# A change to a kernel

A Trainium2 kernel in Tile for eight cores. Each change is traced through the code before it is run; then its result is given, and at the end why.

## The inputs

From the reference program:

~~~python
kernel_name = 'mk_seq_postln_d1_jaxref_r8_3b742f'
~~~

The reference program's inputs, by name, type and shape, before any split over the cores:

~~~text
L0_attn_x: bfloat16 [2, 1024, 128]
L0_attn_W_q: bfloat16 [128, 128]
L0_attn_W_k: bfloat16 [128, 128]
L0_attn_W_v: bfloat16 [128, 128]
L0_attn_W_o: bfloat16 [128, 128]
L0_attn_gn_weight: bfloat16 [128]
L0_attn_gn_bias: bfloat16 [128]
L0_ffn_gate_w: bfloat16 [8, 128]
L0_ffn_expert_bias: bfloat16 [8]
L0_ffn_w1: bfloat16 [8, 128, 352]
L0_ffn_w2: bfloat16 [8, 352, 128]
L0_ffn_w3: bfloat16 [8, 128, 352]
~~~

## The kernel

This version passes the check below.

~~~python
import numpy as np
import ml_dtypes
import concourse.bass as bass
from concourse import mybir
from concourse.replica_groups import CoreAddress, get_dma_mask_from_physical, logical_to_physical_core_id
BF = mybir.dt.bfloat16
F32 = mybir.dt.float32
ALU = mybir.AluOpType
ACTF = mybir.ActivationFunctionType
AX = mybir.AxisListType
H, DH, D, E, HID = 16, 8, 128, 8, 352
G8 = [list(range(8))]
def input_shard_spec():
    return {"L0_attn_x": ("core_a", ("core_b", "hbm"), None)}
def _pack(parts):
    cols, off, pos = [], {}, 0
    for name, a in parts:
        b = np.ascontiguousarray(a).view(np.uint16).reshape(128, -1)
        off[name] = (pos, b.shape[1], a.dtype == np.float32)
        pos += b.shape[1]
        cols.append(b)
    return np.ascontiguousarray(np.concatenate(cols, axis=1)).view(np.float32), off
def _consts():
    bf, f4 = ml_dtypes.bfloat16, np.float32
    gam = np.array([1.0 - 2.0 ** (-5.0 - i) for i in range(H)], dtype=np.float64)
    lg = np.log(gam)
    ch = np.arange(D)
    hh = ch // DH
    bm = (hh[:, None] == hh[None, :]).astype(np.float64)
    cm = np.eye(D) - 1.0 / D
    t = np.arange(256)
    dq = np.exp(lg[hh][:, None] * t[None, :])
    qm = ((ch[:, None] % 32) // 8 == np.arange(4)[None, :]).astype(np.float64)
    s = np.arange(128)
    dk = np.exp(-lg[None, None, :] * (s[:, None, None] + 128.0 * np.arange(2)[None, :, None]))
    wt = np.zeros((D, 8, 8))
    for p in range(8):
        for r in range(8):
            if r // 4 == p // 4 and r < p:
                wt[:, p, r] = np.exp(lg[hh] * 256.0 * (p - r))
    ss = np.arange(128) % 64
    cau = (np.arange(64)[None, :] >= ss[:, None]).astype(np.float64)
    t1 = _pack([("dk", dk.reshape(128, 32).astype(f4)), ("qm", qm.astype(f4)), ("dq", dq.astype(bf)), ("bm", bm.astype(bf))])
    t2 = _pack([("wt", wt.reshape(128, 64).astype(f4)), ("gm", (bm / 8192.0).astype(f4)), ("cau", cau.astype(bf)), ("cm", cm.astype(bf))])
    return t1, t2
def bc(ap, axis, n):
    a = ap.unsqueeze(axis)
    sh = list(a.shape)
    sh[axis] = n
    return a.to_broadcast(sh)
def kernel(tc, ins, outs):
    nc = tc.nc
    V, S, P, T, SP = nc.vector, nc.scalar, nc.gpsimd, nc.tensor, nc.sync
    ET = mybir.EngineType
    out = outs[0]
    (t1_np, o1), (t2_np, o2) = _consts()
    t1_d = nc.inline_tensor(t1_np, name="t1_tab")
    t2_d = nc.inline_tensor(t2_np, name="t2_tab")
    x = ins["L0_attn_x"].rearrange("b t c -> (b t) c")
    with tc.sbuf_pool(name="sb", bufs=1) as sb, tc.psum_pool(name="ps", bufs=1) as ps:
        def st(shape, dt, name):
            return sb.tile(shape, dt, name=name)
        def bank(tag, name, shape=(128, 512), dt=F32):
            return ps.tile(list(shape), dt, name=name, tag=tag)
        ug = st([128, 8, 8], F32, "ug")
        stall = st([128, 8, 4], F32, "stall")
        ev = [[nc.dram_tensor(f"ev{i}{h}", [4, 128, 128], BF) for h in range(2)] for i in range(2)]
        evs = [[e[:, :, :] for e in p] for p in ev]
        with tc.collective(replica_groups=G8, shared_outs=[ug[:], stall[:], *evs[0], *evs[1]], sems=6) as cc, \
                tc.manual_schedule(engines={ET.PE, ET.Activation, ET.DVE, ET.SP}):
            sems = cc.sems
            S.preload_act_table_set("natural_log_exp_and_others")
            pidv = V.partition_id()
            xs0 = st([128, 2, 128], BF, "xs0")
            SP.dma_start(out=xs0[:], in_=x.rearrange("(i p) c -> p i c", p=128))
            wr = {k: st([128, 128], BF, "w" + k) for k in "qkvo"}
            t1 = st([128, t1_np.shape[1]], F32, "t1")
            t2 = st([128, t2_np.shape[1]], F32, "t2")
            def tab(tile, off, name):
                p, n, f = off[name]
                a = tile[:, p // 2:(p + n) // 2]
                return a if f else a.bitcast(BF)
            SP.dma_start(out=wr["k"][:], in_=ins["L0_attn_W_k"][:, :])
            SP.dma_start(out=wr["v"][:], in_=ins["L0_attn_W_v"][:, :])
            SP.dma_start(out=t1[:], in_=t1_d[:, :])
            SP.dma_start(out=wr["q"][:], in_=ins["L0_attn_W_q"][:, :])
            SP.dma_start(out=t2[:], in_=t2_d[:, :])
            SP.dma_start(out=wr["o"][:], in_=ins["L0_attn_W_o"][:, :])
            w1 = st([128, 8, HID], BF, "w1")
            w3 = st([128, 8, HID], BF, "w3")
            w2a = st([128, 8, 256], BF, "w2a")
            w2b = st([96, 8, 128], BF, "w2b")
            w1s, w3s, w2 = ins["L0_ffn_w1"].rearrange("e c h -> c e h"), ins["L0_ffn_w3"].rearrange("e c h -> c e h"), ins["L0_ffn_w2"]
            gw = st([8, 128], BF, "gw")
            gn = st([128, 2], BF, "gn")
            eb = st([128, 8], BF, "eb")
            SP.dma_start(out=gw[:], in_=ins["L0_ffn_gate_w"][:, :])
            SP.dma_start(out=gn[:, 0:1], in_=ins["L0_attn_gn_weight"][:].unsqueeze(1))
            SP.dma_start(out=gn[:, 1:2], in_=ins["L0_attn_gn_bias"][:].unsqueeze(1))
            SP.dma_start(out=eb[:], in_=ins["L0_ffn_expert_bias"][:].partition_broadcast(128))
            dk = tab(t1, o1, "dk").rearrange("p (c h) -> p c h", c=2)
            qm, dq, bm = (tab(t1, o1, n) for n in ("qm", "dq", "bm"))
            wtall, gmat, cau, cmat = (tab(t2, o2, n) for n in ("wt", "gm", "cau", "cm"))
            idt = st([128, 128], BF, "idt")
            ident = idt[:]
            P.memset(ident, 1.0)
            P.affine_select(out=ident, in_=ident, compare_op=ALU.is_equal, fill=0.0, base=0, pattern=[[-1, 128]], channel_multiplier=1)
            v4 = st([128, 2, 4, 4, 32], BF, "v4")
            V.memset(v4[:], 0.0)
            epsv = st([128, 2], F32, "epsv")
            V.memset(epsv[:, 0:1], 1e-5 * 1024)
            V.memset(epsv[:, 1:2], 0.0)
            epst = st([128, 1], F32, "epst")
            V.memset(epst[:], 1e-5)
            mh = st([128, 1], F32, "mh")
            V.memset(mh[:], -0.5)
            on = st([128, 128], BF, "on")
            V.memset(on[:], 1.0)
            tpx = bank("b0", "tpx", (128, 2, 128), BF)
            for i in range(2):
                T.transpose(tpx[:, i, :], xs0[:, i, :], ident)
            xT = st([128, 256], BF, "xT")
            V.tensor_copy(xT[:], tpx[:].rearrange("p i c -> p (i c)"))
            wT = {k: st([128, 128], BF, "wT" + k) for k in "kvq"}
            def wtrans(k, tag):
                tpw = bank(tag, "tp" + k, (128, 128), BF)
                T.transpose(tpw[:], wr[k][:], ident)
                return tpw
            tpk = wtrans("k", "b1")
            S.activation(wT["k"][:], tpk[:], ACTF.Copy)
            tpv = wtrans("v", "b2")
            S.activation(wT["v"][:], tpv[:], ACTF.Copy)
            Kp = bank("b1", "Kp", (128, 2, 128))
            Vp = bank("b2", "Vp", (128, 2, 128))
            for dst, k, i in ((Kp, "k", 0), (Kp, "k", 1), (Vp, "v", 0), (None, "q", 0), (Vp, "v", 1)):
                if dst is None:
                    tpq = wtrans("q", "b6")
                else:
                    T.matmul(dst[:, i, :], xT[:, 128 * i:128 * i + 128], wT[k][:], start=True, stop=True)
            kd = st([128, 2, 128], BF, "kd")
            vb = st([128, 2, 128], BF, "vb")
            V.tensor_tensor(kd[:].rearrange("p c (h d) -> p (c h) d", h=H), Kp[:].rearrange("p c (h d) -> p (c h) d", h=H),
                            bc(dk.rearrange("p c h -> p (c h)"), 2, DH), ALU.mult)
            V.tensor_copy(wT["q"][:], tpq[:])
            S.activation(vb[:], Vp[:], ACTF.Copy, scale=float(8.0 ** -0.5))
            for j in range(4):
                P.tensor_copy(v4[:, :, :, j, 8 * j:8 * j + 8], vb[:].rearrange("p c (g r) -> p c g r", g=4)[:, :, :, 8 * j:8 * j + 8])
            tk = bank("b3", "tk", (128, 2, 128), BF)
            for i in range(2):
                T.transpose(tk[:, i, :], kd[:, i, :], ident)
            qp = bank("b5", "qp", (128, 256))
            T.matmul(qp[:], wT["q"][:], xT[:], start=True, stop=True)
            up3 = bank("b7", "up3", (128, 128))
            T.matmul(up3[:], kd[:, 0, :], vb[:, 0, :], start=True, stop=False)
            T.matmul(up3[:], kd[:, 1, :], vb[:, 1, :], start=False, stop=True)
            up = bank("b0", "up", (128, 3, 128))
            T.matmul(up[:, 1, :], kd[:, 0, :], vb[:, 0, :], start=True, stop=True)
            T.matmul(up[:, 2, :], kd[:, 0, :], vb[:, 0, :], start=True, stop=False)
            T.matmul(up[:, 2, :], kd[0:64, 1, :], vb[0:64, 1, :], start=False, stop=True)
            T.matmul(up[:, 0, :], kd[0:64, 0, :], vb[0:64, 0, :], start=True, stop=True)
            gT = st([128, 8], BF, "gT")
            gtp = bank("b6", "gtp", (128, 8), BF)
            T.transpose(gtp[:], gw[:], ident[0:8, 0:8])
            kT = st([128, 256], BF, "kT")
            S.activation(kT[:], tk[:].rearrange("p i c -> p (i c)"), ACTF.Copy)
            qd = st([128, 256], BF, "qd")
            V.tensor_tensor(qd[:], qp[:], dq, ALU.mult)
            qe = st([128, 4, 256], BF, "qe")
            S.activation(qe[:, 3, :], qd[:], ACTF.Copy, scale=qm[:, 3:4])
            for j in (0, 1, 2):
                V.tensor_scalar(qe[:, j, :], qd[:], qm[:, j:j + 1], None, op0=ALU.mult)
            um = st([128, 128], F32, "um")
            V.tensor_tensor(um[:], up3[:], bm, ALU.mult)
            uc = st([128, 8], F32, "uc")
            V.tensor_reduce(uc[:], um[:].rearrange("p (h d) -> p d h", h=H), AX.X, ALU.add)
            n0 = cc.remote_dma_broadcast_einops(ug[:], uc[:], remote_sem=sems[0], repeat="R p f -> S p R f")
            V.memset(w1[:, 0, 0:1], 0.0)
            SP.dma_start(out=w1[:, 0:4, :], in_=w1s[:, 0:4, :])
            SP.dma_start(out=w3[:, 0:4, :], in_=w3s[:, 0:4, :])
            upr = st([128, 3, 128], BF, "upr")
            cs = st([128, 3, 128], BF, "cs")
            S.activation(upr[:], up[:], ACTF.Copy)
            P.tensor_tensor(cs[:], upr[:], bc(bm, 1, 3), ALU.mult)
            S.activation(gT[:], gtp[:], ACTF.Copy)
            pg = [bank(f"b{1 + g}", f"pg{g}", (128, 2, 4, 64)) for g in range(4)]
            pb = [st([128, 2, 4, 64], BF, f"pb{g}") for g in range(4)]
            pr = [st([128, 2, 4, 64], BF, f"pr{g}") for g in range(3)]
            for c in range(2):
                for g in range(4):
                    for hf in range(2):
                        o = 128 * c + 64 * hf
                        T.matmul(pg[g][64 * hf:64 * hf + 64, c], kT[32 * g:32 * g + 32, o:o + 64], qe[32 * g:32 * g + 32, :, o:o + 64],
                                 start=True, stop=True, tile_position=(32 * g, 64 * hf))
            def pmask(g, src, eng=V):
                eng.tensor_tensor(pb[g][:].rearrange("p c j t -> p (c j) t"), src[:].rearrange("p c j t -> p (c j) t"), bc(cau, 1, 8), ALU.mult)
            rx = st([128, 144], BF, "rx")
            P.tensor_copy(rx[:, 0:128], cmat)
            cgp = bank("b7", "cgp", (128, 8))
            T.matmul(cgp[:], cmat, gT[:], start=True, stop=True)
            for n_, g in enumerate((2, 3, 1)):
                S.activation(pr[n_][:], pg[g][:], ACTF.Copy)
                if n_ == 0:
                    S.activation(rx[:, 128:136], cgp[:], ACTF.Copy)
            pmask(0, pg[0])
            pmask(2, pr[0], P)
            cc.wait_inc(sems[0], n0, acquire=[ug[:]])
            sw = st([128, 8, 8], F32, "sw")
            V.tensor_tensor(sw[:], ug[:], bc(wtall[:, bass.ds(pidv * 8, 8)], 2, 8), ALU.mult)
            V.tensor_tensor(rx[:, 136:144], cgp[:], rx[:, 128:136], ALU.subtract)
            s0 = st([128, 8], F32, "s0")
            V.tensor_reduce(s0[:], sw[:].rearrange("p r d -> p d r"), AX.X, ALU.add)
            sbk = st([128, 16, 8], BF, "sbk")
            V.tensor_tensor(sbk[:], bm.rearrange("p (h d) -> p h d", h=H), bc(s0[:], 1, H), ALU.mult)
            pmask(3, pr[1])
            pmask(1, pr[2])
            y = [bank(f"b{5 + hf}", f"y{hf}", (128, 2, 64)) for hf in range(2)]
            qdv = qd[:].rearrange("p (c f t) -> p c f t", c=2, f=2)
            def ymm(gs):
                for c in range(2):
                    for j in range(4):
                        for g in gs:
                            for hf in range(2):
                                T.matmul(y[hf][32 * g:32 * g + 32, c, :], v4[64 * hf:64 * hf + 64, c, g, j, :], pb[g][64 * hf:64 * hf + 64, c, j, :],
                                         start=False, stop=(c == 1 and j == 3), skip_group_check=True, tile_position=(64 * hf, 32 * g))
            for hf in range(2):
                T.matmul(y[hf][:], sbk[:].rearrange("p h d -> p (h d)"), qdv[:, :, hf, :], start=True, stop=False, skip_group_check=True)
            T.matmul(y[0][:, 1, :], cs[:, 1, :], qdv[:, 1, 0, :], start=False, stop=False, skip_group_check=True)
            T.matmul(y[1][:, 0, :], cs[:, 0, :], qdv[:, 0, 1, :], start=False, stop=False, skip_group_check=True)
            T.matmul(y[1][:, 1, :], cs[:, 2, :], qdv[:, 1, 1, :], start=False, stop=False, skip_group_check=True)
            wo = bank("b0", "wo", (128, 136))
            T.matmul(wo[:, 128:136], wr["o"][:], rx[:, 136:144], start=True, stop=False, skip_group_check=True)
            T.matmul(wo[:], wr["o"][:], rx[:, 0:136], start=False, stop=True, skip_group_check=True)
            ymm((0, 1, 2, 3))
            woc = st([128, 144], BF, "woc")
            wog = st([128, 144], BF, "wog")
            S.activation(woc[:, 0:136], wo[:], ACTF.Copy)
            gnb = st([128, 128], BF, "gnb")
            V.tensor_scalar(gnb[:], on[:], gn[:, 1:2], None, op0=ALU.mult)
            sg = st([128, 4], F32, "sg")
            ysb = st([128, 2, 2, 64], BF, "ysb")
            jk = st([128, 2, 64], BF, "jk")
            jk1 = st([128, 2, 64], BF, "jk1")
            S.activation(ysb[:, :, 0, :], y[0][:], ACTF.Copy, accum_out=sg[:, 2:3])
            S.activation(jk[:], y[0][:], ACTF.Square, accum_out=sg[:, 0:1])
            V.tensor_scalar(ysb[:, :, 1, :], y[1][:], 1.0, None, op0=ALU.mult, op1=ALU.add, accum_out=sg[:, 3:4])
            V.scalar_tensor_tensor(jk1[:], y[1][:], 1.0, ysb[:, :, 1, :], op0=ALU.mult, op1=ALU.mult, accum_out=sg[:, 1:2])
            n1 = cc.remote_dma_broadcast_einops(stall[:], sg[:], remote_sem=sems[1], repeat="R p f -> S p R f")
            V.tensor_tensor(woc[:, 136:144], wo[:, 128:136], woc[:, 128:136], ALU.subtract)
            V.tensor_scalar(wog[:, 0:136], wo[:], gn[:, 0:1], None, op0=ALU.mult)
            V.scalar_tensor_tensor(wog[:, 136:144], wo[:, 128:136], gn[:, 0:1], wog[:, 128:136], op0=ALU.mult, op1=ALU.subtract)
            mv = bank("b3", "mv", (128, 2))
            T.matmul(mv[:], gmat, epsv[:], start=True, stop=False)
            R = [bank(f"b{1 + i}", f"R{i}", (128, 128)) for i in range(2)]
            lgt = bank("b4", "lgt", (128, 2, 8))
            def racc(lhs, rhs, first=False, last=False):
                for i in (1, 0):
                    T.matmul(R[i][:], lhs(i), rhs[:, 0:128], start=first, stop=last, skip_group_check=True)
                for i in range(2):
                    T.matmul(lgt[:, i, :], lhs(i), rhs[:, 136:144], start=(first and i == 0), stop=False, skip_group_check=True)
                    T.matmul(lgt[:, i, :], lhs(i), rhs[:, 128:136], start=False, stop=last, skip_group_check=True)
            racc(lambda i: xT[:, 128 * i:128 * i + 128], rx, first=True)
            cc.wait_inc(sems[1], n1, acquire=[stall[:]])
            red = st([128, 2], F32, "red")
            V.tensor_reduce(red[:], stall[:, bass.ds((pidv // 4) * 4, 4), :].rearrange("p r (f a) -> p f r a", f=2), AX.XY, ALU.add)
            V.memset(w2a[:, 0, 0:1], 0.0)
            SP.dma_start(out=w2a[:], in_=w2[:, 0:256, :].rearrange("e (p k) d -> p e (k d)", k=2))
            SP.dma_start(out=w1[:, 4:8, :], in_=w1s[:, 4:8, :])
            SP.dma_start(out=w3[:, 4:8, :], in_=w3s[:, 4:8, :])
            SP.dma_start(out=w2b[:], in_=w2[:, 256:352, :].rearrange("e p d -> p e d"))
            T.matmul(mv[:], gmat, red[:], start=False, stop=True)
            racc(lambda i: gnb[:], woc)
            warm = bank("b7", "warm", (128, 512))
            def heat(n):
                for _ in range(n):
                    T.matmul(warm[:, 0:128], idt[:], on[:], start=True, stop=True, skip_group_check=True)
            heat(6)
            nv = st([128, 1], F32, "nv")
            V.tensor_scalar(nv[:], mv[:, 1:2], mv[:, 1:2], mv[:, 0:1], op0=ALU.mult, op1=ALU.subtract)
            lv = st([128, 1], F32, "lv")
            rs_ = st([128, 1], F32, "rs_")
            S.activation(lv[:], nv[:], ACTF.Ln, scale=-1.0)
            S.activation(rs_[:], lv[:], ACTF.Exp, scale=-0.5)
            yn = st([128, 256], BF, "yn")
            V.tensor_scalar(yn[:], ysb[:].rearrange("p c f t -> p (c f t)"), mv[:, 1:2], rs_[:], op0=ALU.subtract, op1=ALU.mult)
            racc(lambda i: yn[:, 128 * i:128 * i + 128], wog, last=True)
            heat(13)
            ssq = st([128, 4], F32, "ssq")
            jk2 = st([128, 128], BF, "jk2")
            b6r = st([128, 6], F32, "b6r")
            mx = st([128, 2], F32, "mx")
            le = st([128, 2, 8], F32, "le")
            ex = st([128, 2, 8], F32, "ex")
            den = st([128, 2], F32, "den")
            S.activation(jk2[:], R[0][:], ACTF.Square, scale=float(128.0 ** -0.5), accum_out=ssq[:, 3:4])
            V.bn_stats(b6r[:], R[1][:])
            V.tensor_reduce(mx[:], lgt[:], AX.X, ALU.max)
            V.bn_aggr(ssq[:, 1:3], b6r[:])
            V.tensor_tensor(le[:], lgt[:], bc(mx[:], 2, 8), ALU.subtract)
            lss = st([128, 2], F32, "lss")
            rstd = st([128, 2], F32, "rstd")
            S.activation(lss[:], ssq[:, 2:4], ACTF.Ln, bias=epst[:])
            S.activation(rstd[:], lss[:], ACTF.Exp, scale=-0.5)
            for i in range(2):
                S.activation(ex[:, i, :], le[:, i, :], ACTF.Exp, scale=rstd[:, 1 - i:2 - i], accum_out=den[:, i:i + 1])
            S.preload_act_table(ACTF.Silu)
            bi = st([128, 2, 8], F32, "bi")
            m8 = st([128, 2, 8], F32, "m8")
            sx = st([128, 2, 8], F32, "sx")
            cf = st([128, 2, 8], F32, "cf")
            fac = st([128, 2], F32, "fac")
            x2 = st([128, 2, 128], BF, "x2")
            dg = st([128, 2, 8, 128], BF, "dg")
            xe = st([128, 2, 8, 128], BF, "xe")
            def resid(i):
                V.tensor_scalar(x2[:, i, :], R[i][:], rstd[:, 1 - i:2 - i], None, op0=ALU.mult)
            resid(0)
            x2t = bank("b6", "x2t", (128, 128), BF)
            T.transpose(x2t[:], x2[:, 0, :], ident)
            heat(4)
            xt2 = st([128, 128], BF, "xt2")
            cb = st([128, 8], BF, "cb")
            def route_steps(i):
                yield V.scalar_tensor_tensor(bi[:, i, :], eb[:], den[:, i:i + 1], ex[:, i, :], op0=ALU.mult, op1=ALU.add)
                yield V.reciprocal(fac[:, i:i + 1], den[:, i:i + 1])
                yield V.max(m8[:, i, :], bi[:, i, :])
                yield V.tensor_scalar(sx[:, i, :], ex[:, i, :], fac[:, i:i + 1], None, op0=ALU.mult)
                yield V.scalar_tensor_tensor(cf[:, i, :], bi[:, i, :], m8[:, i, 1:2], sx[:, i, :], op0=ALU.is_ge, op1=ALU.mult)
            def diag(i, e, eng=V):
                eng.tensor_scalar(dg[:, i, e, :], ident, cf[:, i, e:e + 1], None, op0=ALU.mult)
            held = []
            def evac(eng):
                i, a, b, xp = held.pop(0)
                if eng is S:
                    S.activation(xe[:, i, a:b, :], xp[:], ACTF.Copy)
                else:
                    eng.tensor_copy(xe[:, i, a:b, :], xp[:])
            def expand(i, a, b, tag, eng=S):
                xp = bank(tag, "xp", (128, b - a, 128))
                T.matmul(xp[:], x2[:, i, :], dg[:, i, a:b, :], start=True, stop=True)
                held.append((i, a, b, xp))
                if eng is not None:
                    evac(eng)
            steps = route_steps(0)
            for _ in range(4):
                next(steps)
            V.tensor_copy(xt2[:], x2t[:])
            V.scalar_tensor_tensor(cb[:], bi[:, 0, :], m8[:, 0, 1:2], sx[:, 0, :], op0=ALU.is_ge, op1=ALU.mult)
            list(steps)
            for a, b, tag in ((0, 1, "b5"), (1, 2, "b6"), (2, 4, "b0")):
                bp = bank(tag, "bp", (128, b - a, 128))
                for e in range(a, b):
                    T.matmul(bp[:, e - a, :], cb[:, e:e + 1].to_broadcast([128, 128]), ident, start=True, stop=True)
                V.tensor_tensor(xe[:, 0, a:b, :], bp[:], bc(xt2[:], 1, b - a), ALU.mult)
            S.activation(x2[:, 1, :], R[1][:], ACTF.Copy, scale=rstd[:, 0:1])
            for e in (4, 5):
                diag(0, e)
            for e in (6, 7):
                diag(0, e, P)
            O = [bank("b7", "O0", (128, 128)), bank("b0", "O1", (128, 128))]
            nblk = 0
            pend = []
            later = []
            def drain(p):
                i, blk, w, hh, last = p
                for m, (e, k) in enumerate(blk):
                    wd = w2b[:, e, :] if k == 2 else w2a[:, e, 128 * k:128 * k + 128]
                    T.matmul(O[i][:], hh[0:w, m, :], wd, start=False, stop=(last and m == len(blk) - 1))
                if last:
                    stats2(i)
            ln2 = {}
            def stats2(i):
                b6 = st([128, 6], F32, f"b6_{i}")
                b2 = st([128, 2], F32, f"b2_{i}")
                r2 = st([128, 2], F32, f"r2_{i}")
                V.bn_stats(b6[:], O[i][:])
                ln2[i] = (b6, b2, r2)
                if i:
                    aggr2(i)
            def aggr2(i):
                b6, b2, r2 = ln2[i]
                V.bn_aggr(b2[:], b6[:])
                if i == 0:
                    P.tensor_scalar(r2[:, 0:1], b2[:, 1:2], 1e-5, None, op0=ALU.add)
                    P.tensor_tensor(r2[:, 1:2], r2[:, 0:1], mh[:], ALU.pow)
                    P.tensor_scalar(r2[:, 0:1], b2[:, 0:1], r2[:, 1:2], -1.0, op0=ALU.mult, op1=ALU.mult)
                else:
                    S.activation(r2[:, 1:2], b2[:, 1:2], ACTF.Abs_reciprocal_sqrt, bias=epst[:])
            def send(i):
                _, b2, r2 = ln2[i]
                fo = st([128, 128], BF, f"fo{i}")
                if i == 0:
                    S.activation(fo[:], O[i][:], ACTF.Identity, scale=r2[:, 1:2], bias=r2[:, 0:1])
                else:
                    oc = st([128, 128], F32, "oc")
                    V.tensor_scalar(oc[:], O[i][:], b2[:, 0:1], None, op0=ALU.subtract)
                    V.tensor_scalar(fo[:], oc[:], r2[:, 1:2], None, op0=ALU.mult)
                gather(i, fo)
            def gather(i, fo):
                rows = out.rearrange("b t c -> (b t) c").rearrange("(r i p) c -> i r p c", r=8, i=2, p=128)[i]
                (S if i else SP).dma_start(out=rows[0], in_=fo[:])
                for arm in tc.SwitchCoreId([ET.Pool, ET.SP], n=128):
                    me = arm.logical % 8
                    home = logical_to_physical_core_id(arm.logical - me, 0)
                    if me == 0:
                        for h in range(2):
                            got = sum(bin(get_dma_mask_from_physical(logical_to_physical_core_id(arm.logical + r, 0), home)).count("1")
                                      for r in range(4 * h, 4 * h + 4) if r)
                            cc.wait_inc(sems[2 + 2 * i + h], got, acquire=[evs[i][h]])
                            SP.dma_start(out=rows[max(1, 4 * h):4 * h + 4], in_=ev[i][h][1 - h:4, :, :])
                    else:
                        at = CoreAddress.from_physical(home)
                        cc.remote_dma(ev[i][me // 4][me % 4, :, :], fo[:], remote_sem=sems[2 + 2 * i + me // 4], pid=at.pnc, routing_id=at.rid,
                                      dma_engine_mask=get_dma_mask_from_physical(arm.pa.phys, home))
            def gate_up(i, blk, w, par, mid=None):
                gp = bank(f"b{1 + 2 * par}", "gp", (128, 4, 128))
                upp = bank(f"b{2 + 2 * par}", "upp", (128, 4, 128))
                for dst, wgt in ((gp, w1), (upp, w3)):
                    for m, (e, k) in enumerate(blk):
                        ws = wgt[:, e, 256:352] if k == 2 else wgt[:, e, k:256:2]
                        T.matmul(dst[0:w, m, :], ws, xe[:, i, e, :], start=True, stop=True)
                    if mid is not None and dst is gp:
                        mid()
                return gp, upp
            r1 = route_steps(1)
            def first_half():
                next(r1)
                next(r1)
            for n in range(12):
                i, q, b_ = n // 6, (n // 3) % 2, n % 3
                blk = ([(4 * q + a, k) for a in (0, 1) for k in (0, 1)], [(4 * q + a, k) for a in (2, 3) for k in (0, 1)], [(4 * q + a, 2) for a in range(4)])[b_]
                w = 96 if b_ == 2 else 128
                gp, upp = gate_up(i, blk, w, n % 3, first_half if n == 0 else None)
                if n == 0:
                    expand(0, 4, 6, "b7", None)
                    list(r1)
                    for e in range(8):
                        diag(1, e, P)
                if n == 1:
                    expand(0, 6, 8, "b0", None)
                if n == 2:
                    T.matmul(O[0][:], ident, x2[:, 0, :], start=True, stop=False)
                if n in (4, 5, 6, 7):
                    a = 2 * n - 8
                    expand(1, a, a + 2, "b0", None)
                if n == 8:
                    T.matmul(O[1][:], ident, x2[:, 1, :], start=True, stop=False)
                sg_ = sb.tile([128, 4, 128], BF, name="sg_", tag="sg_", bufs=3)
                hh = sb.tile([128, 4, 128], BF, name="hh", tag="hh", bufs=6)
                hs = [(0, 2), (2, 4)] if n == 11 else [(0, 4)]
                for a, b in hs:
                    S.activation(sg_[0:w, a:b], gp[0:w, a:b], ACTF.Silu)
                    V.tensor_tensor(hh[0:w, a:b], upp[0:w, a:b], sg_[0:w, a:b], ALU.mult)
                if n in (0, 1, 4, 5, 6, 7):
                    evac(S)
                if n == 8:
                    aggr2(0)
                if n == 11:
                    send(0)
                pend.append((i, blk, w, hh, n in (5, 11)))
                for _ in range({3: 1, 4: 1, 5: 1, 6: 2, 7: 1}.get(n, 0)):
                    drain(pend.pop(0))
            S.preload_act_table(ACTF.Abs_reciprocal_sqrt)
            while pend:
                drain(pend.pop(0))
            send(1)
~~~

## The check

Each version is built for the chip and then run in the instruction-level simulator with its race detector on. The run must end, and the outputs must be finite and agree with the reference within bounds. A version can fail by a data race, a semaphore race, a deadlock, NaN or inf, wrong values, a read of memory that it has not written, or a refusal by the build. The simulator fills memory that was never written with NaN and refuses most reads of bytes that still belong to an earlier tile. Tile gives a tile its slot at its first write; tiles of one tag take their slots in the order in which the code first writes them, while other ready work may be reordered; a deadlock over slots is found when the kernel is built. The race detector takes semaphore waits and drains, with what follows from them, as order. Queue order serves between TensorE's matmuls and transposes, except in the row-tile case below; on another engine it does not order a compute instruction's write after an earlier compute instruction's read, whatever the distance. It also counts as data races, when nothing orders them, two engines on one PSUM bank and 32-partition quadrant, reads included; two matmuls from different row tiles of one tiling mode into one bank and quadrant; and two Pool instructions in which different Q7 cores both read or both write the same 16 partitions, the cores being counted from each operand's start partition. A wait on an engine's compute instruction covers its earlier compute instructions. Most reads of SBUF or PSUM bytes last written under another tensor's name are refused, padding included.

## Change 1, to the kernel above

~~~diff
--- before.py
+++ after.py
@@ -27,6 +27,7 @@
     ch = np.arange(D)
     hh = ch // DH
     bm = (hh[:, None] == hh[None, :]).astype(np.float64)
+    bg = ((ch[:, None] % 32) // 8 == np.arange(32)[None, :] // 8).astype(np.float64)
     cm = np.eye(D) - 1.0 / D
     t = np.arange(256)
     dq = np.exp(lg[hh][:, None] * t[None, :])
@@ -38,9 +39,9 @@
         for r in range(8):
             if r // 4 == p // 4 and r < p:
                 wt[:, p, r] = np.exp(lg[hh] * 256.0 * (p - r))
-    ss = np.arange(128) % 64
-    cau = (np.arange(64)[None, :] >= ss[:, None]).astype(np.float64)
-    t1 = _pack([("dk", dk.reshape(128, 32).astype(f4)), ("qm", qm.astype(f4)), ("dq", dq.astype(bf)), ("bm", bm.astype(bf))])
+    ss = np.arange(128) % 32
+    cau = (np.arange(32)[None, :] >= ss[:, None]).astype(np.float64)
+    t1 = _pack([("dk", dk.reshape(128, 32).astype(f4)), ("qm", qm.astype(f4)), ("dq", dq.astype(bf)), ("bg", bg.astype(bf))])
     t2 = _pack([("wt", wt.reshape(128, 64).astype(f4)), ("gm", (bm / 8192.0).astype(f4)), ("cau", cau.astype(bf)), ("cm", cm.astype(bf))])
     return t1, t2
 def bc(ap, axis, n):
@@ -63,7 +64,7 @@
         def bank(tag, name, shape=(128, 512), dt=F32):
             return ps.tile(list(shape), dt, name=name, tag=tag)
         ug = st([128, 8, 8], F32, "ug")
-        stall = st([128, 8, 4], F32, "stall")
+        stall = st([128, 8, 8], F32, "stall")
         ev = [[nc.dram_tensor(f"ev{i}{h}", [4, 128, 128], BF) for h in range(2)] for i in range(2)]
         evs = [[e[:, :, :] for e in p] for p in ev]
         with tc.collective(replica_groups=G8, shared_outs=[ug[:], stall[:], *evs[0], *evs[1]], sems=6) as cc, \
@@ -99,7 +100,7 @@
             SP.dma_start(out=gn[:, 1:2], in_=ins["L0_attn_gn_bias"][:].unsqueeze(1))
             SP.dma_start(out=eb[:], in_=ins["L0_ffn_expert_bias"][:].partition_broadcast(128))
             dk = tab(t1, o1, "dk").rearrange("p (c h) -> p c h", c=2)
-            qm, dq, bm = (tab(t1, o1, n) for n in ("qm", "dq", "bm"))
+            qm, dq, bg = (tab(t1, o1, n) for n in ("qm", "dq", "bg"))
             wtall, gmat, cau, cmat = (tab(t2, o2, n) for n in ("wt", "gm", "cau", "cm"))
             idt = st([128, 128], BF, "idt")
             ident = idt[:]
@@ -107,6 +108,8 @@
             P.affine_select(out=ident, in_=ident, compare_op=ALU.is_equal, fill=0.0, base=0, pattern=[[-1, 128]], channel_multiplier=1)
             v4 = st([128, 2, 4, 4, 32], BF, "v4")
             V.memset(v4[:], 0.0)
+            kdm = st([128, 3, 2, 128], BF, "kdm")
+            V.memset(kdm[:], 0.0)
             epsv = st([128, 2], F32, "epsv")
             V.memset(epsv[:, 0:1], 1e-5 * 1024)
             V.memset(epsv[:, 1:2], 0.0)
@@ -142,6 +145,8 @@
             V.tensor_tensor(kd[:].rearrange("p c (h d) -> p (c h) d", h=H), Kp[:].rearrange("p c (h d) -> p (c h) d", h=H),
                             bc(dk.rearrange("p c h -> p (c h)"), 2, DH), ALU.mult)
             V.tensor_copy(wT["q"][:], tpq[:])
+            for b in range(3):
+                V.tensor_copy(kdm[0:32 * b + 32, b, :, :], kd[0:32 * b + 32, :, :])
             S.activation(vb[:], Vp[:], ACTF.Copy, scale=float(8.0 ** -0.5))
             for j in range(4):
                 P.tensor_copy(v4[:, :, :, j, 8 * j:8 * j + 8], vb[:].rearrange("p c (g r) -> p c g r", g=4)[:, :, :, 8 * j:8 * j + 8])
@@ -150,14 +155,21 @@
                 T.transpose(tk[:, i, :], kd[:, i, :], ident)
             qp = bank("b5", "qp", (128, 256))
             T.matmul(qp[:], wT["q"][:], xT[:], start=True, stop=True)
-            up3 = bank("b7", "up3", (128, 128))
-            T.matmul(up3[:], kd[:, 0, :], vb[:, 0, :], start=True, stop=False)
-            T.matmul(up3[:], kd[:, 1, :], vb[:, 1, :], start=False, stop=True)
-            up = bank("b0", "up", (128, 3, 128))
-            T.matmul(up[:, 1, :], kd[:, 0, :], vb[:, 0, :], start=True, stop=True)
-            T.matmul(up[:, 2, :], kd[:, 0, :], vb[:, 0, :], start=True, stop=False)
-            T.matmul(up[:, 2, :], kd[0:64, 1, :], vb[0:64, 1, :], start=False, stop=True)
-            T.matmul(up[:, 0, :], kd[0:64, 0, :], vb[0:64, 0, :], start=True, stop=True)
+            uf = bank("b7", "uf", (128, 32))
+            for c in range(2):
+                for g in range(4):
+                    T.matmul(uf[32 * g:32 * g + 32, :], kd[:, c, 32 * g:32 * g + 32], vb[:, c, 32 * g:32 * g + 32], start=(c == 0), stop=(c == 1),
+                             skip_group_check=True, tile_position=(0, 32 * g))
+            up = bank("b0", "up", (128, 8, 32))
+            for n_ in range(7):
+                for g in range(4):
+                    gs = slice(32 * g, 32 * g + 32)
+                    if n_ == 0:
+                        lhs, rhs, o_ = kd[:, 0, gs], bc(vb[:, 0, gs], 1, 4), up[gs, 4:8, :]
+                    else:
+                        c, b = (n_ - 1) // 3, (n_ - 1) % 3
+                        lhs, rhs, o_ = kdm[:, b, c, gs], vb[:, c, gs], up[gs, 4 * c + b + 1, :]
+                    T.matmul(o_, lhs, rhs, start=(n_ == 0), stop=(n_ == 6), skip_group_check=True, tile_position=(0, 32 * g))
             gT = st([128, 8], BF, "gT")
             gtp = bank("b6", "gtp", (128, 8), BF)
             T.transpose(gtp[:], gw[:], ident[0:8, 0:8])
@@ -167,35 +179,36 @@
             V.tensor_tensor(qd[:], qp[:], dq, ALU.mult)
             qe = st([128, 4, 256], BF, "qe")
             S.activation(qe[:, 3, :], qd[:], ACTF.Copy, scale=qm[:, 3:4])
+            um = st([128, 32], F32, "um")
+            uc = st([128, 8], F32, "uc")
+            V.tensor_tensor(um[:], uf[:], bg, ALU.mult)
             for j in (0, 1, 2):
                 V.tensor_scalar(qe[:, j, :], qd[:], qm[:, j:j + 1], None, op0=ALU.mult)
-            um = st([128, 128], F32, "um")
-            V.tensor_tensor(um[:], up3[:], bm, ALU.mult)
-            uc = st([128, 8], F32, "uc")
-            V.tensor_reduce(uc[:], um[:].rearrange("p (h d) -> p d h", h=H), AX.X, ALU.add)
+                if j == 0:
+                    V.tensor_reduce(uc[:], um[:].rearrange("p (h d) -> p d h", h=4), AX.X, ALU.add)
             n0 = cc.remote_dma_broadcast_einops(ug[:], uc[:], remote_sem=sems[0], repeat="R p f -> S p R f")
             V.memset(w1[:, 0, 0:1], 0.0)
             SP.dma_start(out=w1[:, 0:4, :], in_=w1s[:, 0:4, :])
             SP.dma_start(out=w3[:, 0:4, :], in_=w3s[:, 0:4, :])
-            upr = st([128, 3, 128], BF, "upr")
-            cs = st([128, 3, 128], BF, "cs")
-            S.activation(upr[:], up[:], ACTF.Copy)
-            P.tensor_tensor(cs[:], upr[:], bc(bm, 1, 3), ALU.mult)
+            upr = st([128, 7, 32], BF, "upr")
+            cs = st([128, 7, 32], BF, "cs")
+            S.activation(upr[:], up[:, 1:8, :], ACTF.Copy)
+            P.tensor_tensor(cs[:], upr[:], bc(bg, 1, 7), ALU.mult)
             S.activation(gT[:], gtp[:], ACTF.Copy)
-            pg = [bank(f"b{1 + g}", f"pg{g}", (128, 2, 4, 64)) for g in range(4)]
-            pb = [st([128, 2, 4, 64], BF, f"pb{g}") for g in range(4)]
-            pr = [st([128, 2, 4, 64], BF, f"pr{g}") for g in range(3)]
+            pg = [bank(f"b{1 + g}", f"pg{g}", (128, 2, 4, 32)) for g in range(4)]
+            pb = [st([128, 2, 4, 32], BF, f"pb{g}") for g in range(4)]
+            pr = [st([128, 2, 4, 32], BF, f"pr{g}") for g in range(3)]
             for c in range(2):
-                for g in range(4):
-                    for hf in range(2):
-                        o = 128 * c + 64 * hf
-                        T.matmul(pg[g][64 * hf:64 * hf + 64, c], kT[32 * g:32 * g + 32, o:o + 64], qe[32 * g:32 * g + 32, :, o:o + 64],
-                                 start=True, stop=True, tile_position=(32 * g, 64 * hf))
+                for b in range(4):
+                    o = 128 * c + 32 * b
+                    for g in range(4):
+                        T.matmul(pg[g][32 * b:32 * b + 32, c], kT[32 * g:32 * g + 32, o:o + 32], qe[32 * g:32 * g + 32, :, o:o + 32],
+                                 start=True, stop=True, tile_position=(32 * g, 32 * b))
             def pmask(g, src, eng=V):
                 eng.tensor_tensor(pb[g][:].rearrange("p c j t -> p (c j) t"), src[:].rearrange("p c j t -> p (c j) t"), bc(cau, 1, 8), ALU.mult)
             rx = st([128, 144], BF, "rx")
             P.tensor_copy(rx[:, 0:128], cmat)
-            cgp = bank("b7", "cgp", (128, 8))
+            cgp = bank("b0", "cgp", (128, 8))
             T.matmul(cgp[:], cmat, gT[:], start=True, stop=True)
             for n_, g in enumerate((2, 3, 1)):
                 S.activation(pr[n_][:], pg[g][:], ACTF.Copy)
@@ -209,41 +222,52 @@
             V.tensor_tensor(rx[:, 136:144], cgp[:], rx[:, 128:136], ALU.subtract)
             s0 = st([128, 8], F32, "s0")
             V.tensor_reduce(s0[:], sw[:].rearrange("p r d -> p d r"), AX.X, ALU.add)
-            sbk = st([128, 16, 8], BF, "sbk")
-            V.tensor_tensor(sbk[:], bm.rearrange("p (h d) -> p h d", h=H), bc(s0[:], 1, H), ALU.mult)
+            sbk = st([128, 4, 8], BF, "sbk")
+            V.tensor_tensor(sbk[:], bg.rearrange("p (h d) -> p h d", h=4), bc(s0[:], 1, 4), ALU.mult)
             pmask(3, pr[1])
             pmask(1, pr[2])
-            y = [bank(f"b{5 + hf}", f"y{hf}", (128, 2, 64)) for hf in range(2)]
-            qdv = qd[:].rearrange("p (c f t) -> p c f t", c=2, f=2)
-            def ymm(gs):
-                for c in range(2):
-                    for j in range(4):
-                        for g in gs:
-                            for hf in range(2):
-                                T.matmul(y[hf][32 * g:32 * g + 32, c, :], v4[64 * hf:64 * hf + 64, c, g, j, :], pb[g][64 * hf:64 * hf + 64, c, j, :],
-                                         start=False, stop=(c == 1 and j == 3), skip_group_check=True, tile_position=(64 * hf, 32 * g))
-            for hf in range(2):
-                T.matmul(y[hf][:], sbk[:].rearrange("p h d -> p (h d)"), qdv[:, :, hf, :], start=True, stop=False, skip_group_check=True)
-            T.matmul(y[0][:, 1, :], cs[:, 1, :], qdv[:, 1, 0, :], start=False, stop=False, skip_group_check=True)
-            T.matmul(y[1][:, 0, :], cs[:, 0, :], qdv[:, 0, 1, :], start=False, stop=False, skip_group_check=True)
-            T.matmul(y[1][:, 1, :], cs[:, 2, :], qdv[:, 1, 1, :], start=False, stop=False, skip_group_check=True)
             wo = bank("b0", "wo", (128, 136))
             T.matmul(wo[:, 128:136], wr["o"][:], rx[:, 136:144], start=True, stop=False, skip_group_check=True)
             T.matmul(wo[:], wr["o"][:], rx[:, 0:136], start=False, stop=True, skip_group_check=True)
-            ymm((0, 1, 2, 3))
+            y = [bank(t_, f"y{b}", (128, 2, 32)) for b, t_ in enumerate(("b5", "b6", "b7", "b3"))]
+            qdv = qd[:].rearrange("p (c b t) -> p c b t", c=2, b=4)
+            for c in (1, 0):
+                for k in range(4):
+                    for g in range(4):
+                        b = (g + k) % 4
+                        if c or b:
+                            gs = slice(32 * g, 32 * g + 32)
+                            T.matmul(y[b][gs, c, :], cs[gs, 4 * c + b - 1, :], qdv[gs, c, b, :], start=(c == 1), stop=False,
+                                     skip_group_check=True, tile_position=(32 * g, 32 * g))
+            for g in (0, 2, 3, 1):
+                for c in range(2):
+                    for j in range(4):
+                        for b in range(4):
+                            bs = slice(32 * b, 32 * b + 32)
+                            T.matmul(y[b][32 * g:32 * g + 32, c, :], v4[bs, c, g, j, :], pb[g][bs, c, j, :], start=False, stop=False,
+                                     skip_group_check=True, tile_position=(32 * b, 32 * g))
+                if g == 0:
+                    for k in range(4):
+                        for h in range(4):
+                            b = (h + k) % 4
+                            hs_ = slice(32 * h, 32 * h + 32)
+                            T.matmul(y[b][hs_], sbk[hs_].rearrange("p h d -> p (h d)"), qdv[hs_, :, b, :], start=False, stop=False,
+                                     skip_group_check=True, tile_position=(32 * h, 32 * h))
             woc = st([128, 144], BF, "woc")
             wog = st([128, 144], BF, "wog")
             S.activation(woc[:, 0:136], wo[:], ACTF.Copy)
             gnb = st([128, 128], BF, "gnb")
             V.tensor_scalar(gnb[:], on[:], gn[:, 1:2], None, op0=ALU.mult)
-            sg = st([128, 4], F32, "sg")
-            ysb = st([128, 2, 2, 64], BF, "ysb")
-            jk = st([128, 2, 64], BF, "jk")
-            jk1 = st([128, 2, 64], BF, "jk1")
-            S.activation(ysb[:, :, 0, :], y[0][:], ACTF.Copy, accum_out=sg[:, 2:3])
-            S.activation(jk[:], y[0][:], ACTF.Square, accum_out=sg[:, 0:1])
-            V.tensor_scalar(ysb[:, :, 1, :], y[1][:], 1.0, None, op0=ALU.mult, op1=ALU.add, accum_out=sg[:, 3:4])
-            V.scalar_tensor_tensor(jk1[:], y[1][:], 1.0, ysb[:, :, 1, :], op0=ALU.mult, op1=ALU.mult, accum_out=sg[:, 1:2])
+            sg = st([128, 8], F32, "sg")
+            ysb = st([128, 2, 4, 32], BF, "ysb")
+            jk = [st([128, 2, 32], BF, f"jk{b}") for b in range(4)]
+            S.activation(ysb[:, :, 0, :], y[0][:], ACTF.Copy, accum_out=sg[:, 4:5])
+            S.activation(jk[0][:], y[0][:], ACTF.Square, accum_out=sg[:, 0:1])
+            for b in (3, 1, 2):
+                V.tensor_scalar(ysb[:, :, b, :], y[b][:], 1.0, None, op0=ALU.mult, op1=ALU.add, accum_out=sg[:, 4 + b:5 + b])
+            S.activation(jk[3][:], y[3][:], ACTF.Square, accum_out=sg[:, 3:4])
+            for b in (1, 2):
+                V.scalar_tensor_tensor(jk[b][:], y[b][:], 1.0, ysb[:, :, b, :], op0=ALU.mult, op1=ALU.mult, accum_out=sg[:, b:b + 1])
             n1 = cc.remote_dma_broadcast_einops(stall[:], sg[:], remote_sem=sems[1], repeat="R p f -> S p R f")
             V.tensor_tensor(woc[:, 136:144], wo[:, 128:136], woc[:, 128:136], ALU.subtract)
             V.tensor_scalar(wog[:, 0:136], wo[:], gn[:, 0:1], None, op0=ALU.mult)
@@ -281,7 +305,7 @@
             S.activation(lv[:], nv[:], ACTF.Ln, scale=-1.0)
             S.activation(rs_[:], lv[:], ACTF.Exp, scale=-0.5)
             yn = st([128, 256], BF, "yn")
-            V.tensor_scalar(yn[:], ysb[:].rearrange("p c f t -> p (c f t)"), mv[:, 1:2], rs_[:], op0=ALU.subtract, op1=ALU.mult)
+            V.tensor_scalar(yn[:], ysb[:].rearrange("p c b t -> p (c b t)"), mv[:, 1:2], rs_[:], op0=ALU.subtract, op1=ALU.mult)
             racc(lambda i: yn[:, 128 * i:128 * i + 128], wog, last=True)
             heat(13)
             ssq = st([128, 4], F32, "ssq")
~~~

### Trace

1. The hunks, in order.
 - `_consts`: `bm` leaves the `t1` table for `bg` [128,32]; `cau` becomes [128,32] with period 32.
 - `stall` grows to [128,8,8].
 - New SBUF `kdm` [128,3,2,128], memset, then three copies from `kd`.
 - `up3` becomes `uf` (b7, [128,32]); `up` becomes [128,8,32] (b0); both take column-tiled matmuls.
 - `um`, `uc`, `upr`, `cs` shrink to 32-wide blocks.
 - `pg`, `pb`, `pr` become [128,2,4,32], with 32-row, 32-column tiles.
 - `cgp` moves from b7 to b0.
 - `sbk` becomes [128,4,8].
 - `y` becomes four tiles in b5, b6, b7, b3, filled by three families of 32x32-tile matmuls.
 - `sg`, `ysb`, `jk` and the statistics follow; `yn` is renamed in its rearrange.

2. Tables. `bg[ch,n]` is 1 where (ch%32)//8 equals n//8, the 32-wide diagonal block of the old mask. `bm` is still computed in numpy, because `gm` uses `bm / 8192.0`. No kernel line still reads a `bm` access pattern: `um`, `cs` and `sbk` all take `bg`. The offsets come from `_pack`, and 32 bf16 columns are a whole number of fp32 words. This closes.

3. `kdm`. Does every element exist before the PE reads it? `V.memset(kdm[:], 0.0)` covers all of it. The copies overwrite partitions 0..31, 0..63 and 0..95 for b=0,1,2, each starting at partition 0. Writer and reader use the same tile name, and Tile traces the memset, the copies and the matmuls. Closed.

4. `uf` and `up`. For `uf`, each quadrant g gets c=0 with start and c=1 without. K is 128, so every tile sits at row 0, `(0, 32*g)`; only columns differ.
 For `up`, n_=0 writes slots 4..7 with start, clearing the quadrant's bits over the bank. n_=1..3 then write slots 1..3, where bits are clear, so they overwrite. n_=4..6 add the masked c=1 prefix to slots 5..7. Slot 4 is chunk 0 in full. Slot 0 is never written, and the read is `up[:, 1:8, :]`. The n_=0 moving shape is [128,4,32], which matches the output. No fault here.

5. `pg`. For c=0, b=1, g=2 the tile is at (64,32), writing `pg[2][32:64, 0]`, bank b3. Could two row tiles meet in one bank? Row tile g writes only bank b(1+g), so no. Partition 32b+s holds key s of block b and the columns are queries t in the block, which agrees with `cau`, `ss = arange(128) % 32`. Closed.

6. `cgp` in b0. Tag order there is tpx, up, cgp, wo. `cgp` waits for the S copy into `upr`; `wo` waits for the S copy into `rx` and V's subtract, which stand earlier in the code and need nothing from `wo`. b7 goes uf, y2, warm; b3 goes pg2, y3, mv; b5 and b6 take y0 and y1 after qp and gtp. No cycle of slots appears.

7. `y` values. `cs` index 4c+b-1: c=1,b=0 gives 3, which is `up` slot 4; c=0,b=1 gives 0, slot 1; c=1,b=3 gives 6, slot 7. With `start=(c == 1)`, each (b, quadrant g) is cleared once, on its first matmul; the c=0 columns then have clear bits and overwrite first. `y[0]` column block c=0 is first written by a `v4` matmul in quadrant 0 and by an `sbk` matmul in the other quadrants, and overwrites too. The sums would be right if every write lands.

8. Which row tiles write one bank and quadrant of `y`? The lines:
 - cs: `T.matmul(y[b][gs, c, :], ..., tile_position=(32 * g, 32 * g))`
 - v4: `T.matmul(y[b][32 * g:32 * g + 32, c, :], ..., tile_position=(32 * b, 32 * g))`
 - sbk: `tile_position=(32 * h, 32 * h)` into `y[b][hs_]`.

 First trip: c=1, k=0, g=0, b=0: row tile 0 into b5, quadrant 0. Then k=1, g=0: b=1, row tile 0 into b6, quadrant 0. First v4 trip, g=0, c=0, j=0: b=0 is row tile 0 into b5, the same row tile; b=1 is row tile 32 into b6, quadrant 0. Row tiles 0 and 32 thus both write bank b6, quadrant 0.
 A later trip, sbk h=2, k=3: b=1, row tile 64 into b6, quadrant 2. The last v4 group but one, g=3, b=1, uses row tile 32 into b6, quadrant 3, after sbk h=3 wrote it from row tile 96. All operands have 32 rows and 32 output columns, so this is one tiling mode.

9. Does anything order them? The three families sit on the PE queue back to back. Program order alone does not serve: the Trainium skill's PSUM page reports that two TensorE writes from different row tiles of one mode into one bank and quadrant raise the collision error, and leaves the synchronisation to software; the check says the same of queue order. With no drain between them, an order here would come from an engine that waits on a cs matmul, or on a later one, and on which the PE then waits. `pb[2]` comes from Pool and `pr[0]`; `sbk` from `ug` and `bg`; `pb[3]` and `pb[1]` from `pr`. None depends on a cs matmul. Readers of `y` come only after all three families. No matmul of another mode separates cs from v4. Tile gives same-engine TensorE pairs queue order only. The question stays open as an unordered pair.

10. The removed lines: the old `sbk` and `cs` matmuls into `y` used all 128 rows, and `ymm` put only row tile 64*hf into `y[hf]`. Within the one tiled mode, a bank had a single row tile there. The new code loses that property.

11. The rest, briefly. `sg` holds squares in 0..3 and sums in 4..7, all eight written; `(f a)` with f=2 gives a=4, so `red` is right. `ysb` is (c, b, t), token order, as `yn` reads it. `y[3]` is read by V and then by S, a same-bank pair on two engines that Tile serialises. The semaphores and their counts are untouched.

12. Weighing. Values, slots and operand shapes hold. The cs/v4 pair in b6, quadrant 0, and the sbk/v4 pairs are certain on every schedule, because nothing in the printed code orders them. The forecast is a data race on PSUM between row tiles, first met when the v4 group g=0 follows the cs group.

Verdict before the run: it fails with a data race (chance of passing: 6 in 100).

### Result

The version failed with a data race.

~~~text
concourse.bass_interp.WorkerRaceCondition: Worker process crashed during simulation: 1 (exit code 1), 4 (exit code 1), 5 (exit code 1), 6 (exit code 1), 7 (exit code 1), 8 (exit code 1)
Worker 1 raised bass_rust.PsumBankConflict: PSUM bank conflict (core 0): PE WRITE(y1_320) and the earlier PE WRITE(y1_320) both use PSUM bank 3, partitions 0-31, and nothing orders them: the earlier instruction is PE instruction #208 and engine PE is only synchronized with PE instructions through #164. PSUM collision: two Tensor Engine matmuls from different row tiles (stationary operands at SBUF partitions 0 and 32, tiling mode 32x32) write the same PSUM bank quadrant (partitions 0-31 and 0-31) without ordering. The PE array runs different row tiles of one tiling mode concurrently; on trn2 th [cut]
Prior Instruction I-342 :  PE Matmult out=[dt.float32@y1_320_set:[[64, 32], [1, 32]]] in=[dt.bfloat16@qd_233_set+32:[[256, 32], [1, 32]], dt.bfloat16@cs_249_set:[[224, 32], [1, 32]]] start_tensor_calc=False stop_tensor_calc=False tile_size=(32, 32) tile_position=(0, 0) ldweights=False  layer=timed_kernel
Current Instruction I-352 :  PE Matmult out=[dt.float32@y1_320_set:[[64, 32], [1, 32]]] in=[dt.bfloat16@pb0_257_set+8192:[[256, 32], [1, 32]], dt.bfloat16@v4_138_set+32768:[[1024, 32], [1, 32]]] start_tensor_calc=False stop_tensor_calc=False tile_size=(32, 32) tile_position=(32, 0) ldweights=False  layer=timed_kernel
Prior Instruction Traceback:
File "kernel.py", line 240, in kernel
T.matmul(y[b][gs, c, :], cs[gs, 4 * c + b - 1, :], qdv[gs, c, b, :], start=(c == 1), stop=False,
Current Instruction Traceback:
File "kernel.py", line 247, in kernel
~~~

## Trying a fix

Steps 8 and 9 found this: row tile 0 (cs) and row tile 32 (v4) write y1, partitions 0-31, unordered. The sbk/v4 pairs share the slip. Repair: both families use full 128-row matmuls with block-diagonal operands, leaving `y[b]` only v4's row tile 32b.

~~~diff
--- before.py
+++ after.py
@@ -111,4 +111,8 @@
             kdm = st([128, 3, 2, 128], BF, "kdm")
             V.memset(kdm[:], 0.0)
+            cs = st([128, 7, 128], BF, "cs")
+            V.memset(cs[:], 0.0)
+            sbk = st([128, 16, 8], BF, "sbk")
+            V.memset(sbk[:], 0.0)
             epsv = st([128, 2], F32, "epsv")
             V.memset(epsv[:, 0:1], 1e-5 * 1024)
@@ -192,7 +196,8 @@
             SP.dma_start(out=w3[:, 0:4, :], in_=w3s[:, 0:4, :])
             upr = st([128, 7, 32], BF, "upr")
-            cs = st([128, 7, 32], BF, "cs")
             S.activation(upr[:], up[:, 1:8, :], ACTF.Copy)
-            P.tensor_tensor(cs[:], upr[:], bc(bg, 1, 7), ALU.mult)
+            for g in range(4):
+                gs = slice(32 * g, 32 * g + 32)
+                V.tensor_tensor(cs[gs, :, gs], upr[gs, :, :], bc(bg[gs, :], 1, 7), ALU.mult)
             S.activation(gT[:], gtp[:], ACTF.Copy)
             pg = [bank(f"b{1 + g}", f"pg{g}", (128, 2, 4, 32)) for g in range(4)]
@@ -223,6 +228,7 @@
             s0 = st([128, 8], F32, "s0")
             V.tensor_reduce(s0[:], sw[:].rearrange("p r d -> p d r"), AX.X, ALU.add)
-            sbk = st([128, 4, 8], BF, "sbk")
-            V.tensor_tensor(sbk[:], bg.rearrange("p (h d) -> p h d", h=4), bc(s0[:], 1, 4), ALU.mult)
+            for g in range(4):
+                gs = slice(32 * g, 32 * g + 32)
+                V.tensor_tensor(sbk[gs, 4 * g:4 * g + 4, :], bg[gs, :].rearrange("p (h d) -> p h d", h=4), bc(s0[gs, :], 1, 4), ALU.mult)
             pmask(3, pr[1])
             pmask(1, pr[2])
@@ -233,11 +239,7 @@
             qdv = qd[:].rearrange("p (c b t) -> p c b t", c=2, b=4)
             for c in (1, 0):
-                for k in range(4):
-                    for g in range(4):
-                        b = (g + k) % 4
-                        if c or b:
-                            gs = slice(32 * g, 32 * g + 32)
-                            T.matmul(y[b][gs, c, :], cs[gs, 4 * c + b - 1, :], qdv[gs, c, b, :], start=(c == 1), stop=False,
-                                     skip_group_check=True, tile_position=(32 * g, 32 * g))
+                for b in range(4):
+                    if c or b:
+                        T.matmul(y[b][:, c, :], cs[:, 4 * c + b - 1, :], qdv[:, c, b, :], start=(c == 1), stop=False, skip_group_check=True)
             for g in (0, 2, 3, 1):
                 for c in range(2):
@@ -248,10 +250,6 @@
                                      skip_group_check=True, tile_position=(32 * b, 32 * g))
                 if g == 0:
-                    for k in range(4):
-                        for h in range(4):
-                            b = (h + k) % 4
-                            hs_ = slice(32 * h, 32 * h + 32)
-                            T.matmul(y[b][hs_], sbk[hs_].rearrange("p h d -> p (h d)"), qdv[hs_, :, b, :], start=False, stop=False,
-                                     skip_group_check=True, tile_position=(32 * h, 32 * h))
+                    for b in range(4):
+                        T.matmul(y[b][:], sbk[:].rearrange("p h d -> p (h d)"), qdv[:, :, b, :], start=False, stop=False, skip_group_check=True)
             woc = st([128, 144], BF, "woc")
             wog = st([128, 144], BF, "wog")
~~~

In the 32x32 mode each `y` tile now sees one row tile; the full matmuls are another mode, as in the passing kernel. Zeros outside the diagonal blocks keep the sums, and the c=1 start clears all four quadrants once per bank. New risks are a full matmul following tiled ones into the same bank, about 2 KiB more SBUF per partition, and a fault hidden behind this one, such as the missing stop flags. They look small. Chance of passing: 84 in 100.

The patched version passed the check.

The run confirms that the reported pair and anything behind it are gone; it was not run on a chip. The patch cures the fault. It gives up the 32x32 tiling of `cs` and `sbk` and Pool's masking of `cs`, now four V instructions. The product into `sbk` likewise becomes four V instructions. A full `bm` table in `t1` might allow one mask instruction instead. "about 2 KiB more SBUF per partition" is 1,536 bytes: 1,344 for `cs`, 192 for `sbk`. The `stop` flags, left alone, passed.

## Why change 1 failed

The rule, from the check and the PSUM page: different row tiles of one tiling mode may not write one bank and quadrant unordered, and software must supply the order. The old kernel was protected because its `cs` and `sbk` matmuls ran over the full array, and row tile `64 * hf` alone wrote `y[hf]` in the tiled mode.

A chip can be harmed where the two writes overlap in time: the page measured error 1004 at four or more fp32 columns, and the two reported matmuls write 32 each.

The trace in hindsight. The forecast was right; steps 8 and 9 hold and decided it, with the bank, the mode and the missing order. Step 1 is wrong on one tile: `uc` does not shrink and stays [128,8]; only its place and the rearrange that feeds it change. That has no part in the race. The two later examples in step 8 are both true but lie in different quadrants: the v4 partner of the h=2, k=3 write is g=2, and the h=3 write into `y[1]` that the g=3 group meets comes at k=2. The run settles step 9's open pair. The sbk/v4 pairs, the same slip in a second place, were never reached by a run; the patched version lacks them. Its pass in the simulator also leaves no failure in the slot order of step 6.

To carry over. When matmuls that write one PSUM bank are cut into smaller array tiles, list the row tile of every matmul family per bank and 32-partition quadrant; two different row tiles of one mode there need an order that TensorE queue order does not give.
